# A bf16 scratch pair and an added DMA transpose on the sync queue, between the score gather and the late output-base copies

A Trainium2 kernel in raw Bass, reviewed for correctness before it was run.

## The reference

~~~python
import numpy as np
import jax
import jax.numpy as jnp
def _softmax(x, axis=-1):
    return jax.nn.softmax(x, axis=axis)
def _gelu(x):
    return jax.nn.gelu(x, approximate=True)
def _silu(x):
    return jax.nn.silu(x)
def _sigmoid(x):
    return jax.nn.sigmoid(x)
def _layernorm(x, axis=-1, eps=1e-05):
    m = jnp.mean(x, axis=axis, keepdims=True)
    v = jnp.var(x, axis=axis, keepdims=True)
    return (x - m) / jnp.sqrt(v + eps)
def _scatter_add(tgt, idx, src, axis=0):
    return tgt.at[idx].add(src)
def _segment_sum(src, seg, n):
    return jax.ops.segment_sum(src, seg, n)
kernel_name = 'mk_adaln_ffn_d1_seqx_r2_4e4282'
def setup_inputs(seed: int=0):
    np.random.seed(seed)
    _w = jnp.asarray
    def _rec_inputs():
        import jax
        import jax.numpy as jnp
        _rk = jax.random.key(seed)
        x = -0.0003929 + 0.9999 * jax.random.normal(jax.random.fold_in(_rk, 1), (8, 512, 512), jnp.float32)
        _lenS = 512 - jax.random.randint(jax.random.fold_in(_rk, 7), (8,), 0, max(1, 512 // 4) + 1, jnp.int32)
        _lenS2 = 512 - jax.random.randint(jax.random.fold_in(_rk, 8), (8,), 0, max(1, 512 // 4) + 1, jnp.int32)
        cond_256 = -0.0209273 + 1.04763 * jax.random.normal(jax.random.fold_in(_rk, 11), (8, 128), jnp.float32)
        return (x, cond_256)
    x, cond_256 = _rec_inputs()
    def _L0_cond_setup():
        import jax, jax.numpy as jnp
        import numpy as np
        EPS = 1e-08
        def hamilton(q1, q2):
            w1, x1, y1, z1 = (q1[..., i, :] for i in range(4))
            w2, x2, y2, z2 = (q2[..., i, :] for i in range(4))
            w = w1 * w2 - x1 * x2 - y1 * y2 - z1 * z2
            x = w1 * x2 + x1 * w2 + y1 * z2 - z1 * y2
            y = w1 * y2 - x1 * z2 + y1 * w2 + z1 * x2
            z = w1 * z2 + x1 * y2 - y1 * x2 + z1 * w2
            return jnp.stack([w, x, y, z], axis=-2)
        def _normalize(q):
            return q / jnp.sqrt(jnp.sum(q * q, axis=0, keepdims=True) + EPS)
        key = jax.random.key(seed)
        k1, k2, k3, k4 = jax.random.split(key, 4)
        B, T, d_model = (4, 2048, 512)
        quat_dim = d_model // 4
        x = jax.random.normal(k1, (B, T, d_model), dtype=jnp.float32)
        q_left = jax.random.normal(k2, (4, quat_dim), dtype=jnp.float32)
        q_right = jax.random.normal(k3, (4, quat_dim), dtype=jnp.float32)
        spectral_gate = jax.random.uniform(k4, (1, 1, 1, quat_dim), dtype=jnp.float32)
        return {'x': x, 'q_left': q_left, 'q_right': q_right, 'spectral_gate': spectral_gate}
    _L0_cond_all = _L0_cond_setup()
    _L0_cond_in = {k: v for k, v in _L0_cond_all.items() if k in ('q_right', 'spectral_gate')}
    del _L0_cond_all
    def _L0_ffn_setup():
        import math
        import jax, jax.numpy as jnp
        import numpy as np
        D_MODEL = 512
        NUM_EXPERTS = 8
        D_FF_EXPERT = max(64, int(D_MODEL * 4 * 0.25))
        THRESHOLD = 0.9
        CAP_FACTOR = 1.0
        INIT_STD = 0.02
        def _xmoe_route(probs):
            N, E = probs.shape
            order = jnp.argsort(-probs, axis=-1)
            p_sorted = jnp.take_along_axis(probs, order, axis=-1)
            csum = jnp.cumsum(p_sorted, axis=-1)
            reached = (csum >= THRESHOLD).at[:, -1].set(True)
            k_idx = jnp.argmax(reached, axis=-1)
            select_prefix = jnp.arange(E)[None, :] <= k_idx[:, None]
            rows = jnp.arange(N)[:, None]
            assign_mask = jnp.zeros((N, E), dtype=bool).at[rows, order].set(select_prefix)
            rank = jnp.arange(1, E + 1, dtype=probs.dtype)[None, :]
            R_sorted = jnp.where(select_prefix, p_sorted - rank, jnp.full_like(p_sorted, -1000000000.0))
            R = jnp.zeros((N, E), dtype=probs.dtype).at[rows, order].set(R_sorted)
            capacity = int(math.ceil(N / E) * CAP_FACTOR)
            C = min(capacity, N)
            tok_order = jnp.argsort(-R, axis=0)
            topC = tok_order[:C, :]
            keep = jnp.zeros((N, E), dtype=bool).at[topC, jnp.arange(E)[None, :]].set(True)
            final_mask = assign_mask & keep
            return jnp.where(final_mask, probs, jnp.zeros_like(probs))
        key = jax.random.key(seed)
        k_x, k_g, k_w1, k_w2 = jax.random.split(key, 4)
        B, T = (4, 1024)
        x = jax.random.normal(k_x, (B, T, D_MODEL), dtype=jnp.float32)
        bound = 1.0 / math.sqrt(D_MODEL)
        gate_w = jax.random.uniform(k_g, (NUM_EXPERTS, D_MODEL), minval=-bound, maxval=bound, dtype=jnp.float32)
        w1 = INIT_STD * jax.random.normal(k_w1, (NUM_EXPERTS, D_FF_EXPERT, D_MODEL), dtype=jnp.float32)
        w2 = INIT_STD * jax.random.normal(k_w2, (NUM_EXPERTS, D_MODEL, D_FF_EXPERT), dtype=jnp.float32)
        return {'x': x, 'gate_w': gate_w, 'w1': w1, 'w2': w2}
    _L0_ffn_all = _L0_ffn_setup()
    _L0_ffn_in = {k: v for k, v in _L0_ffn_all.items() if k in ('gate_w', 'w1', 'w2')}
    del _L0_ffn_all
    return {'x': x, 'cond_256': cond_256, 'L0_cond_q_right': _L0_cond_in['q_right'], 'L0_cond_spectral_gate': _L0_cond_in['spectral_gate'], 'L0_ffn_gate_w': _L0_ffn_in['gate_w'], 'L0_ffn_w1': _L0_ffn_in['w1'], 'L0_ffn_w2': _L0_ffn_in['w2']}
def reference(x, cond_256, L0_cond_q_right, L0_cond_spectral_gate, L0_ffn_gate_w, L0_ffn_w1, L0_ffn_w2):
    import jax
    import jax.numpy as jnp
    def _L0_cond_ref(x, q_left, q_right, spectral_gate):
        import jax, jax.numpy as jnp
        import numpy as np
        EPS = 1e-08
        def hamilton(q1, q2):
            w1, x1, y1, z1 = (q1[..., i, :] for i in range(4))
            w2, x2, y2, z2 = (q2[..., i, :] for i in range(4))
            w = w1 * w2 - x1 * x2 - y1 * y2 - z1 * z2
            x = w1 * x2 + x1 * w2 + y1 * z2 - z1 * y2
            y = w1 * y2 - x1 * z2 + y1 * w2 + z1 * x2
            z = w1 * z2 + x1 * y2 - y1 * x2 + z1 * w2
            return jnp.stack([w, x, y, z], axis=-2)
        def _normalize(q):
            return q / jnp.sqrt(jnp.sum(q * q, axis=0, keepdims=True) + EPS)
        B, T, d_model = x.shape
        quat_dim = d_model // 4
        x_quat = x.reshape(B, T, 4, quat_dim)
        x_spectral = jnp.fft.fft(x_quat, axis=1)
        x_filtered = jnp.fft.ifft(x_spectral * spectral_gate, axis=1).real.astype(x.dtype)
        q_left_n = _normalize(q_left)
        q_right_n = _normalize(q_right)
        conj_sign = jnp.array([1.0, -1.0, -1.0, -1.0], dtype=x.dtype)[:, None]
        q_right_conj = q_right_n * conj_sign
        x_right = hamilton(x_filtered, q_right_conj)
        x_rotated = hamilton(q_left_n, x_right)
        return x_rotated.reshape(B, T, d_model)
    def _L0_ffn_ref(x, gate_w, w1, w2):
        import math
        import jax, jax.numpy as jnp
        import numpy as np
        D_MODEL = 512
        NUM_EXPERTS = 8
        D_FF_EXPERT = max(64, int(D_MODEL * 4 * 0.25))
        THRESHOLD = 0.9
        CAP_FACTOR = 1.0
        INIT_STD = 0.02
        def _xmoe_route(probs):
            N, E = probs.shape
            order = jnp.argsort(-probs, axis=-1)
            p_sorted = jnp.take_along_axis(probs, order, axis=-1)
            csum = jnp.cumsum(p_sorted, axis=-1)
            reached = (csum >= THRESHOLD).at[:, -1].set(True)
            k_idx = jnp.argmax(reached, axis=-1)
            select_prefix = jnp.arange(E)[None, :] <= k_idx[:, None]
            rows = jnp.arange(N)[:, None]
            assign_mask = jnp.zeros((N, E), dtype=bool).at[rows, order].set(select_prefix)
            rank = jnp.arange(1, E + 1, dtype=probs.dtype)[None, :]
            R_sorted = jnp.where(select_prefix, p_sorted - rank, jnp.full_like(p_sorted, -1000000000.0))
            R = jnp.zeros((N, E), dtype=probs.dtype).at[rows, order].set(R_sorted)
            capacity = int(math.ceil(N / E) * CAP_FACTOR)
            C = min(capacity, N)
            tok_order = jnp.argsort(-R, axis=0)
            topC = tok_order[:C, :]
            keep = jnp.zeros((N, E), dtype=bool).at[topC, jnp.arange(E)[None, :]].set(True)
            final_mask = assign_mask & keep
            return jnp.where(final_mask, probs, jnp.zeros_like(probs))
        B, T, D = x.shape
        N = B * T
        xf = x.reshape(N, D)
        probs = jax.nn.softmax(xf @ gate_w.T, axis=-1)
        scores_sel = _xmoe_route(probs)
        h = jax.nn.gelu(jnp.einsum('nd,efd->enf', xf, w1), approximate=False)
        y_e = jnp.einsum('enf,edf->end', h, w2)
        y = jnp.einsum('ne,end->nd', scores_sel, y_e)
        return y.reshape(B, T, D)
    x = x + _L0_ffn_ref(_L0_cond_ref(x, cond_256, L0_cond_q_right, L0_cond_spectral_gate), L0_ffn_gate_w, L0_ffn_w1, L0_ffn_w2)
    return x
_drawn_inputs = setup_inputs
def setup_inputs(seed=0):
    import zlib
    import numpy as np
    out = dict(_drawn_inputs(seed))
    spreads = {}
    factors = {'cond_256': 7.649,
     'L0_cond_q_right': 7.571,
     'L0_cond_spectral_gate': 8.0,
     'L0_ffn_gate_w': 8.0,
     'L0_ffn_w1': 7.603,
     'L0_ffn_w2': 7.558}
    for name, (base, spread) in spreads.items():
        noise = np.random.default_rng([zlib.crc32(name.encode()), seed]).standard_normal(out[name].shape)
        drawn = base * np.exp(spread * noise) if base else spread * noise
        out[name] = jnp.asarray(drawn.astype(out[name].dtype))
    for name, factor in factors.items():
        out[name] = (out[name] * factor).astype(out[name].dtype)
    return out
~~~

## The kernel before

This version passed the check below.

Parts that the change does not touch are left out, as marked.

~~~python
import numpy as np
from contextlib import ExitStack
import concourse.bass as bass
from concourse import mybir
FP32 = mybir.dt.float32
F32R = mybir.dt.float32r
FP16 = mybir.dt.float16
U32 = mybir.dt.uint32
I32 = mybir.dt.int32
ALU = mybir.AluOpType
ACT = mybir.ActivationFunctionType
AX = mybir.AxisListType
P = 128
B, T_SEQ, D = 8, 512, 512
N = B * T_SEQ
NT = N // P
E, F = 8, 512
CAP = N // E
C4 = D // P
F4 = F // P
S4 = CAP // P
LAST = E - 1
TG = 512
NG = N // TG
TPG = TG // P
CHUNKS = ((0, 8), (8, 16), (16, 24), (24, 32))
GW = 32
XRING = 4
KV, KA = 4, 3
KT = KV + KA
ROUNDS = 7
TC = P // E
NR = NT + 1
ZW = 3 * E
UNASSIGNED = 16.0
SPARE = CAP
EARLY = 7 * N // 8
NEPS = 1e-8
THRESHOLD = 0.9
KEY_ULP = 2.0 ** -23
ABOVE = 2.0 ** -24 * (1 + 2.0 ** -20)
G8, G9 = 2.0 ** -8, 2.0 ** -9
WIDTH, WIDTH1 = 0.25, 0.125
BINS = ([(0.0, 0.0 - G9)] + [(31 * k * G8, 31 * k * G8 - G9) for k in range(1, 8)]
        + [(1.25, 1.5 - G9), (447 * G8, 447 * G8 - G9), (2.25, 682 * G8), (745 * G8, 745 * G8 - G9), (3.375, 3.75 - G9),
           (4.375, 1228 * G8), (5.375, 1493 * G8), (6.375, 1755 * G8), (7.375, 2015 * G8), (8.5, 8.5 - WIDTH)])
TL = len(BINS) - 1
SPLIT = 1.25
NL = TL * E
def table(*columns):
    spans, at = {}, 0
    for name, width in columns:
        spans[name] = (at, at + width)
        at += width
    return spans, at
CF, NCF = table(("ident", P))
CG, NCG = table(("sel", E), ("slot", S4), ("start", KT), ("need", KT), ("step", ROUNDS * KT), ("offset", ROUNDS * KT),
                ("tops", NL))
CA, NCA = table(("same", P), ("ones", P), ("levels", NL))
CH, NCH = table(("iota", CAP), ("chunks", P), ("lower", P), ("diff", P), ("shift", P), ("nwrap", P), ("wrap", P),
                ("rowbase", 2))
QA, QB, QG = 13, 29, 45
QS = QG + E * C4
NQ = QS + 32
SA = [[1, -1, -1, -1], [1, 1, -1, 1], [1, 1, 1, -1], [1, -1, 1, 1]]
SB = [[1, 1, 1, 1], [-1, 1, -1, 1], [-1, 1, 1, -1], [-1, -1, 1, 1]]
def build(nc, xt_d, x_d, small_d, w1_d, w2_d, cf_d, cg_d, ca_d, ch_d, out_d):
    probs_d = nc.dram_tensor("probs_scratch", (N * ZW, 1), FP32, kind="Internal").ap()
    ctx = ExitStack()
    with ctx:
        ctx.enter_context(nc.allow_low_precision(reason="counts up to 256 are exact in float16"))
        def sb(name, shape, dt=FP32):
            return ctx.enter_context(nc.sbuf_tensor(name, shape, dt))
        def sem(name):
            return ctx.enter_context(nc.semaphore(name))
        cf = sb("cf", [P, NCF])
        cg = sb("cg", [P, NCG])
        ca = sb("ca", [P, NCA], FP16)
        ch = sb("ch", [P, NCH], FP16)
        small = sb("small", [P, NQ])
        cfv = lambda k: cf[:, CF[k][0]:CF[k][1]]
        cgv = lambda k: cg[:, CG[k][0]:CG[k][1]]
        cav = lambda k: ca[:, CA[k][0]:CA[k][1]]
        chv = lambda k: ch[:, CH[k][0]:CH[k][1]]
        sq = sb("sq", [P, 12])
        nrm = sb("nrm", [P, 12])
        facA = sb("facA", [P, 4, 4])
        facB = sb("facB", [P, 4, 4])
        ham = sb("ham", [P, 4, 4, 4])
        rot = sb("rot", [P, 4, 4])
        gprod = sb("gprod", [P, C4, E, C4])
        gfold = sb("gfold", [P, C4, GW])
        region = sb("region", [P, XRING * C4 * TG])
        xt = region[:, :].rearrange("p (r c n) -> p r c n", r=XRING, c=C4)
        probs = sb("probs", [P, NT, ZW])
        key = sb("key", [P, NT, E])
        cent = sb("cent", [P, 2, TPG * 2, E])
        key16 = sb("key16", [P, TPG * 2, E], FP16)
        rmax = sb("rmax", [P, 2, TPG * 2])
        rsum = sb("rsum", [P, 2, TPG * 2])
        csum = sb("csum", [P, TPG * 2, E])
        left = sb("left", [P, TPG * 2, E])
        below = sb("below", [P, NL])
        top = sb("top", [P, 1])
        keys = sb("keys", [P, N // TC])
        hits = region[:, 0:KT * N // TC // 2].bitcast(FP16).rearrange("p (k n) -> p k n", k=KT)
        base = sb("base", [P, 2, KT])
        thr = sb("thr", [P, 2, KT])
        nxt = sb("nxt", [P, KT])
        cnt = sb("cnt", [P, 2, KT], FP16)
        passed = sb("passed", [P, KT])
        best = sb("best", [P, 1])
        edge = sb("edge", [P, 2])
        scale = sb("scale", [P, 3])
        tb = sb("tb", [P, E])
        mask = sb("mask", [P, E, 2, NT], FP16)
        seg = sb("seg", [P, E * 2 * NT], FP16)
        incl = sb("incl", [P, E, 2, NT], FP16)
        rows = sb("rows", [P, E, 2, NR], FP16)
        begin = sb("begin", [P, E, 2])
        after = [sb(f"after{i}", [P, 2, CAP], FP16) for i in range(2)]
        before_slot = sb("before_slot", [P, S4, NT], FP16)
        tabf = sb("tabf", [P, S4])
        tabg = sb("tabg", [P, S4])
        tabx = sb("tabx", [P, S4])
        scat = sb("scat", [P, E, S4], U32)
        gath = sb("gath", [P, E, S4], U32)
        pidx = sb("pidx", [P, E, S4], U32)
        w1raw = sb("w1raw", [P, 2, C4, F])
        w2raw = sb("w2raw", [P, F4, D])
        w1rot = sb("w1rot", [P, C4, F])
        w1h = [sb(f"w1h{i}", [P, C4, F], F32R) for i in range(2)]
        w1l = [sb(f"w1l{i}", [P, C4, F], F32R) for i in range(2)]
        w2h = [sb(f"w2h{i}", [P, F4, D], F32R) for i in range(2)]
        w2l = [sb(f"w2l{i}", [P, F4, D], F32R) for i in range(2)]
        xg = [sb("xg", [P, S4, D])[:, :, :], region[:, 0:S4 * D].rearrange("p (s d) -> p s d", s=S4)]
        xh = sb("xh", [P, C4, CAP], F32R)
        xl = sb("xl", [P, C4, CAP], F32R)
        hf = sb("hf", [P, 2, CAP])
        hh = sb("hh", [P, F4, CAP], F32R)
        hl = sb("hl", [P, F4, CAP], F32R)
        score = sb("score", [P, 2, S4])
        ysb = sb("ysb", [P, S4, D])
        warm = sb("warm", [P, 1])
        ahead = xg[0][:, 0, :].bitcast(FP16)[:, 0:2 * TPG * 2 * E * (E - 1)].rearrange("p (b t e k) -> p b t e k", b=2, e=E, k=E - 1)
        mass = xg[0][:, 1, 0:TPG * 2 * E * (E - 1)].rearrange("p (t e k) -> p t e k", e=E, k=E - 1)
        lev = [sb("lev", [P, TPG * 2, NL], FP16)[:, :, :],
               xg[0][:, 2:4, :].rearrange("p s d -> p (s d)").bitcast(FP16)[:, 0:TPG * 2 * NL].rearrange("p (t l) -> p t l", l=NL)]
        parts = hf[:, :, 0:P]
        diag = ysb[:, :, :].rearrange("p s d -> p (s d)").rearrange("p (q c) -> p q c", c=P)
        bank = [ctx.enter_context(nc.psum_tensor(f"bank{i}", [P, 512], FP32)) for i in range(8)]
        xbank, hbank, ybank = bank[0:2], bank[2:4], bank[4:6]
        vbank = bank[6][:, 0:S4 * NR].rearrange("p (s r) -> p s r", r=NR)
        x0bank = lambda s: bank[(0, 1, 4, 5)[s]][:, :].rearrange("p (c n) -> p c n", c=C4)
        pbank, lbank, rbank, nbank = bank[1:3], [bank[0], bank[3]], bank[4:6], bank[7]
        fbank, kbank, cbank, obank, dbank = [bank[i] for i in (0, 3, 4, 5)], bank[6], bank[1:3], bank[3], bank[7]
        HALF = CAP // 2
        halved = lambda a, n: a[:, 2 * (n % 2):2 * (n % 2) + 2, HALF * (n // 2):HALF * (n // 2 + 1)]
        tiled = lambda a, e, n: halved(a, n) if e == 0 else a[:, n, :]
        paired = lambda a, e: a.rearrange("p (f n) -> p f n", f=2) if e == 0 else a
        starts_of = lambda n, e0, e1: (obank[:, 0:2 * (e1 - e0)] if n == 0 else
                                       dbank[:, 512 - 2 * (e1 - e0):512]).rearrange("p (e m) -> p e m", m=2)
        small_in, cf_in, cg_in, ca_in, ch_in = (sem(n) for n in ("small_in", "cf_in", "cg_in", "ca_in", "ch_in"))
        xt_in = [sem(f"xt_in{i}") for i in range(XRING)]
        w1_in = [sem(f"w1_in{i}") for i in range(2)]
        w2_in = sem("w2_in")
        out_base, probs_out = sem("out_base"), sem("probs_out")
        squares, roots = sem("squares"), sem("roots")
        rot_ready, diag_ready, fold_mm = sem("rot_ready"), sem("diag_ready"), sem("fold_mm")
        gate_folded, parts_mm, parts_ev, logits_mm = sem("gate_folded"), sem("parts_mm"), sem("parts_ev"), sem("logits_mm")
        dve_step, blank_ready = sem("dve_step"), sem("blank_ready")
        centred, exped, prob_ready = sem("centred"), sem("exped"), sem("prob_ready")
        ahead_ready, rank_mm = sem("ahead_ready"), sem("rank_mm")
        lev_ready, lev_mm = sem("lev_ready"), sem("lev_mm")
        key_ready, key_mm = sem("key_ready"), sem("key_mm")
        thr_ready, cnt_v, cnt_a, cnt_mm = sem("thr_ready"), sem("cnt_v"), sem("cnt_a"), sem("cnt_mm")
        base_ready, tb_mm = sem("base_ready"), sem("tb_mm")
        incl_ready, off_mm, rows_mm, rows_ready, begin_ready = (
            sem(n) for n in ("incl_ready", "off_mm", "rows_mm", "rows_ready", "begin_ready"))
        after_ready, v_mm, gath_ready, slots_ready = (sem(n) for n in ("after_ready", "v_mm", "gath_ready", "slots_ready"))
        xg_in = [[sem(f"xg_in{b}{i}") for i in range(S4)] for b in range(2)]
        score_in = [sem(f"score_in{i}") for i in range(2)]
        xt_mm, x_hi, x_lo = sem("xt_mm"), sem("x_hi"), sem("x_lo")
        w1_term, w1_rot, w1_hi, w1_lo = sem("w1_term"), sem("w1_rot"), sem("w1_hi"), sem("w1_lo")
        w2_hi, w2_lo = sem("w2_hi"), sem("w2_lo")
        h_mm, h_act, h_hi, h_lo = sem("h_mm"), sem("h_act"), sem("h_hi"), sem("h_lo")
        y_mm, y_ev = sem("y_mm"), sem("y_ev")
        added = [sem(f"added{i}") for i in range(S4)]
        block = ctx.enter_context(nc.Block())
        @block.sync
        def _(sp):
            sp.dma_start(small[:, :], small_d).then_inc(small_in, 16)
            def load_x(g):
                if g >= XRING:
                    sp.wait_ge(parts_mm, g - XRING + 1)
                sp.dma_start(xt[:, g % XRING], xt_d[g]).then_inc(xt_in[g % XRING], 16)
            def load_w1(e):
                if e >= 2:
                    sp.wait_ge(w1_rot, C4 * (e - 1))
                sp.dma_start(w1raw[:, e % 2], w1_d[e]).then_inc(w1_in[e % 2], 16)
            def load_w2(e):
                if e >= 1:
                    sp.wait_ge(w2_lo, e)
                if e == 1:
                    sp.wait_ge(xt_mm, S4)
                sp.dma_start(w2raw[:, :, :], w2_d[e]).then_inc(w2_in, 16)
            load_x(0)
            sp.dma_start(cf[:, :], cf_d).then_inc(cf_in, 16)
            load_x(1)
            sp.dma_start(ca[:, :], ca_d).then_inc(ca_in, 16)
            for g in range(2, NG):
                load_x(g)
            sp.dma_start(cg[:, :], cg_d).then_inc(cg_in, 16)
            sp.dma_start(ch[:, :], ch_d).then_inc(ch_in, 16)
            load_w1(0)
            load_w1(1)
            load_w2(0)
            sp.dma_start(out_d[0:EARLY, :], x_d[0:EARLY, :]).then_inc(out_base, 16)
            sp.wait_ge(prob_ready, len(CHUNKS))
            sp.dma_start(probs_d.rearrange("(p n) o -> p (n o)", p=P),
                         probs[:, :, :].rearrange("p t e -> p (t e)")).then_inc(probs_out, 16)
            sp.wait_ge(score_in[0], 16 * S4)
            sp.dma_start(out_d[EARLY:N, :], x_d[EARLY:N, :]).then_inc(out_base, 16)
            sp.dma_start(out_d[N:N + SPARE, :], x_d[0:SPARE, :]).then_inc(out_base, 16)
            for e in range(1, E):
                load_w2(e)
                if e + 1 < E:
                    load_w1(e + 1)
            for s in range(S4):
                sp.wait_ge(added[s], 16 * E)
        @block.gpsimd
        def _(pool):
            nc.gpsimd.memset(after[0][:, 0, :], 0.0).then_inc(blank_ready, 1)
            def gather_x(e):
                pool.wait_ge(gath_ready, e + 1)
                if e >= 2:
                    pool.wait_ge(xt_mm, C4 * (e - 1))
                for s in range(S4):
                    pool.indirect_dma_start(xg[e % 2][:, s, :], None, x_d,
                                            bass.IndirectOffsetOnAxis(gath[:, e, s:s + 1], 0)).then_inc(xg_in[e % 2][s], 16)
            def gather_scores(e):
                pool.wait_ge(slots_ready, e + 1)
                if e >= 2:
                    pool.wait_ge(y_ev, S4 * (e - 1))
                for s in range(S4):
                    pool.indirect_dma_start(score[:, e % 2, s:s + 1], None, probs_d,
                                            bass.IndirectOffsetOnAxis(pidx[:, e, s:s + 1], 0)).then_inc(score_in[e % 2], 16)
            def scatter(e, s):
                if 1 <= e < LAST and s == 0:
                    for k in range(S4):
                        pool.wait_ge(added[k], 16 * e)
                pool.wait_ge(y_ev, S4 * e + s + 1)
                pool.indirect_dma_start(out_d, bass.IndirectOffsetOnAxis(scat[:, e, s:s + 1], 0), ysb[:, s, :], None,
                                        compute_op=ALU.add if e < LAST else ALU.bypass).then_inc(added[s], 16)
            def gather_sums():
                pool.wait_ge(xt_mm, C4 * LAST)
                for k in range(S4):
                    pool.wait_ge(added[k], 16 * LAST)
                for s in range(S4):
                    pool.indirect_dma_start(xg[E % 2][:, s, :], None, out_d,
                                            bass.IndirectOffsetOnAxis(scat[:, LAST, s:s + 1], 0)).then_inc(xg_in[E % 2][s], 16)
            gather_x(0)
            gather_x(1)
            pool.wait_ge(probs_out, 16)
            gather_scores(0)
            for e in range(E):
                if e == LAST:
                    gather_sums()
                if e + 2 < E:
                    gather_x(e + 2)
                if e == 0:
                    pool.wait_ge(out_base, 48)
                for s in range(S4):
                    scatter(e, s)
                if e + 1 < E:
                    gather_scores(e + 1)
        @block.scalar
        def _(act):
            act.wait_ge(squares, 1)
            nc.scalar.activation(nrm[:, 4:6], nrm[:, 2:4], ACT.Sqrt).then_inc(roots, 1)
            def w1_first(e, j):
                if j == 0:
                    act.wait_ge(w1_in[e % 2], 16 * (e // 2 + 1))
                    act.wait_ge(w1_lo, C4 * e)
                nc.scalar.activation(w1rot[:, j, :], w1raw[:, e % 2, 0, :], ACT.Copy, scale=rot[:, j, 0:1]).then_inc(w1_term, 1)
            def w1_high(e, j):
                act.wait_ge(w1_rot, C4 * e + j + 1)
                if e >= 2:
                    act.wait_ge(h_mm, F4 * (e - 1))
                nc.scalar.activation(w1h[e % 2][:, j, :], w1rot[:, j, :], ACT.Copy).then_inc(w1_hi, 1)
            def w2_high(e):
                act.wait_ge(w2_in, 16 * (e + 1))
                if e >= 2:
                    act.wait_ge(y_mm, S4 * (e - 1))
                nc.scalar.activation(w2h[e % 2][:, :, :], w2raw[:, :, :], ACT.Copy).then_inc(w2_hi, 1)
            def x_high(e, j):
                act.wait_ge(xt_mm, C4 * e + j + 1)
                nc.scalar.activation(xh[:, j, :], xbank[j % 2][:, :], ACT.Copy).then_inc(x_hi, 1)
            def x_high0(s):
                act.wait_ge(xt_mm, s + 1)
                nc.scalar.activation(xh[:, :, s * P:(s + 1) * P], x0bank(s), ACT.Copy).then_inc(x_hi, 1)
            def hidden(e, f):
                n = F4 * e + f
                act.wait_ge(h_mm, n + 1)
                if n >= 2:
                    act.wait_ge(h_lo, n - 1)
                nc.scalar.activation(hf[:, n % 2, :], hbank[n % 2][:, :], ACT.Gelu).then_inc(h_act, 1)
                act.wait_ge(h_act, n + 1)
                if e >= 1:
                    act.wait_ge(y_mm, S4 * e)
                nc.scalar.activation(tiled(hh, e, f), paired(hf[:, n % 2, :], e), ACT.Copy).then_inc(h_hi, 1)
            def y_out(e, s):
                n = S4 * e + s
                act.wait_ge(y_mm, n + 1)
                if s == 0:
                    act.wait_ge(score_in[e % 2], 16 * S4 * (e // 2 + 1))
                if e >= 1:
                    act.wait_ge(added[s], 16 * e)
                nc.scalar.activation(ysb[:, s, :], ybank[n % 2][:, :], ACT.Copy,
                                     scale=score[:, e % 2, s:s + 1]).then_inc(y_ev, 1)
            nc.scalar.activation(warm[:, :], small[:, 0:1], ACT.Exp)
            def diagonal(j):
                if j == 0:
                    act.wait_ge(rot_ready, 1)
                    act.wait_ge(cf_in, 16)
                for i in range(C4):
                    last = nc.scalar.activation(diag[:, j * C4 + i, :], cfv("ident"), ACT.Copy, scale=rot[:, j, i:i + 1])
                last.then_inc(diag_ready, 1)
            def part_out(g):
                act.wait_ge(parts_mm, g + 1)
                if g >= 2:
                    act.wait_ge(logits_mm, g - 1)
                nc.scalar.activation(parts[:, g % 2, :], pbank[g % 2][:, 0:P], ACT.Copy).then_inc(parts_ev, 1)
            def exp(c):
                act.wait_ge(centred, c + 1)
                nc.scalar.activation(cent[:, c % 2], cent[:, c % 2], ACT.Exp).then_inc(exped, 1)
            def w1_folded(j):
                act.wait_ge(fold_mm, j + 1)
                nc.scalar.activation(w1rot[:, j, :], fbank[j][:, :], ACT.Copy).then_inc(w1_rot, 1)
            def rows_out(n, e0, e1):
                act.wait_ge(rows_mm, n + 1)
                w = e1 - e0
                nc.scalar.activation(rows[:, e0:e1, :, 0:NT],
                                     dbank[:, 0:2 * w * NT].rearrange("p (e m t) -> p e m t", m=2, t=NT),
                                     ACT.Copy).then_inc(rows_ready, 1)
                if n == 1:
                    nc.scalar.activation(begin[:, e0:e1], starts_of(n, e0, e1), ACT.Copy).then_inc(begin_ready, 1)
            g = 0
            for c, (_, hi) in enumerate(CHUNKS):
                while g < hi // TPG:
                    if g < C4:
                        diagonal(g)
                    part_out(g)
                    g += 1
                exp(c)
            for r in range(ROUNDS):
                act.wait_ge(thr_ready, r + 1)
                if r >= 2:
                    act.wait_ge(cnt_mm, r - 1)
                for k in range(KV, KT):
                    last = nc.scalar.activation(hits[:, k, :], keys[:, :], ACT.Sign, bias=thr[:, r % 2, k:k + 1],
                                                accum_out=cnt[:, r % 2, k:k + 1])
                last.then_inc(cnt_a, 1)
                if r % 2 == 1:
                    w1_folded(r // 2)
                elif r >= 2:
                    w1_high(0, r // 2 - 1)
            w1_folded(3)
            w1_high(0, 3)
            rows_out(0, 0, 2)
            w2_high(0)
            nc.scalar.activation(warm[:, :], cfv("ident")[:, 0:1], ACT.Gelu)
            x_high0(0)
            x_high0(1)
            rows_out(1, 2, E)
            x_high0(2)
            w1_first(1, 0)
            for e in range(E):
                more = e + 1 < E
                hidden(e, 0)
                if e == 0:
                    x_high0(3)
                if more:
                    w1_first(e + 1, 1)
                hidden(e, 1)
                if more:
                    w1_high(e + 1, 0)
                hidden(e, 2)
                if more:
                    w1_high(e + 1, 1)
                    w1_first(e + 1, 2)
                hidden(e, 3)
                if more:
                    x_high(e + 1, 0)
                    x_high(e + 1, 1)
                    w1_first(e + 1, 3)
                    w1_high(e + 1, 2)
                    y_out(e, 0)
                    x_high(e + 1, 2)
                    x_high(e + 1, 3)
                    w1_high(e + 1, 3)
                    y_out(e, 1)
                    w2_high(e + 1)
                    y_out(e, 2)
                    if e + 2 < E:
                        w1_first(e + 2, 0)
                    y_out(e, 3)
        @block.vector
        def _(dve):
            steps = [0]
            def then(ins):
                steps[0] += 1
                ins.then_inc(dve_step, 1)
                dve.wait_ge(dve_step, steps[0])
            def rotate_w1(e, j):
                dst = w1rot[:, j, :]
                dve.wait_ge(w1_term, C4 * (e - 1) + j + 1)
                for i in range(1, C4):
                    ins = nc.vector.scalar_tensor_tensor(dst, w1raw[:, e % 2, i, :], rot[:, j, i:i + 1], dst,
                                                         ALU.mult, ALU.add)
                    if i < C4 - 1:
                        then(ins)
                ins.then_inc(w1_rot, 1)
# ... lines 424 to 659 left out
        def _(pe):
# ... lines 661 to 687 left out
            def keep_clock(n, spare, blank=None):
                at, row = (cav("ones"), chv("iota")) if blank is None else (blank[:, 0:P], blank)
                for _ in range(n):
                    nc.tensor.matmul(spare[:, :], at, row, start=True, stop=True)
            def split_product(dst, ah, al, bh, bl, first, last):
                nc.tensor.matmul(dst, ah, bh, start=first, stop=False)
# ... lines 694 to 789 left out
            for c in range(len(CHUNKS)):
                gate(2 * c)
                if c == 0:
                    pe.wait_ge(cf_in, 16)
                if c >= 2:
                    count_levels(c - 2)
# ... lines 796 to 822 left out
            for r in range(ROUNDS):
# ... lines 824 to 826 left out
                nc.tensor.matmul(cbank[r % 2][:, 0:KT], chv("chunks"), cnt[:, r % 2, :],
                                 start=True, stop=True).then_inc(cnt_mm, 1)
            keep_clock(2, nbank)
            pe.wait_ge(base_ready, 1)
            nc.tensor.matmul(kbank[:, 0:E], edge[:, 1:2].to_broadcast([P, P]), cgv("sel"),
                             start=True, stop=True).then_inc(tb_mm, 1)
            keep_clock(5, nbank)
            def count_before(n, e0, e1):
# ... lines 835 to 837 left out
                ends = incl[:, e0:e1, :, NT - 1]
                nc.tensor.matmul(starts_out, chv("lower"), ends, start=True, stop=False)
                nc.tensor.matmul(starts_out[:, :, 1], cav("ones"), ends[:, :, 0], start=False, stop=True).then_inc(off_mm, 1)
                steps_out = dbank[:, 0:2 * w * NT].rearrange("p (e m t) -> p e m t", m=2, t=NT)
                ends = incl[:, e0:e1, :, NT - 1:NT].to_broadcast([P, w, 2, NT])
                nc.tensor.matmul(steps_out, chv("diff"), incl[:, e0:e1], start=True, stop=False)
                nc.tensor.matmul(steps_out, chv("shift"), ends, start=False, stop=False)
                nc.tensor.matmul(steps_out[:, :, 1, :], chv("nwrap"), incl[:, e0:e1, 0, :], start=False, stop=False)
                nc.tensor.matmul(steps_out[:, :, 1, :], chv("wrap"), ends[:, :, 0, :],
                                 start=False, stop=True).then_inc(rows_mm, 1)
            pe.wait_ge(w1_rot, C4)
            count_before(0, 0, 2)
# ... lines 850 to 919 left out
def kernel(x, cond_256, L0_cond_q_right, L0_cond_spectral_gate, L0_ffn_gate_w, L0_ffn_w1, L0_ffn_w2):
# ... lines 921 to 936 left out
    for name, a in (("xt", xt), ("x", rows), ("small", small), ("w1", w1), ("w2", w2), ("cf", cf), ("cg", cg), ("ca", ca), ("ch", ch)):
        arrays[f"in_{name}"] = a
        aps.append(nc.dram_tensor(f"in_{name}", a.shape, mybir.dt.from_np(a.dtype), kind="ExternalInput").ap())
    out = nc.dram_tensor("out", (N + SPARE, D), FP32, kind="ExternalOutput").ap()
# ... lines 941 to 944 left out
~~~

## The change

The change adds two 128×128 bf16 SBUF tensors and one crossbar DMA transpose from the first into the second. The transpose is issued from the sync engine after expert 0's scores have been gathered and before the remaining rows of `x` are copied to `out`. It uses the existing `cf_in` semaphore for its completion, and the rest of the pipeline keeps its order.

~~~diff
--- before.py
+++ after.py
@@ -110,8 +110,10 @@
         cnt = sb("cnt", [P, 2, KT], FP16)
         passed = sb("passed", [P, KT])
         best = sb("best", [P, 1])
         edge = sb("edge", [P, 2])
+        tra = sb("tra", [P, 128], mybir.dt.bfloat16)
+        trb = sb("trb", [P, 128], mybir.dt.bfloat16)
         scale = sb("scale", [P, 3])
         tb = sb("tb", [P, E])
         mask = sb("mask", [P, E, 2, NT], FP16)
         seg = sb("seg", [P, E * 2 * NT], FP16)
@@ -219,8 +221,9 @@
             sp.wait_ge(prob_ready, len(CHUNKS))
             sp.dma_start(probs_d.rearrange("(p n) o -> p (n o)", p=P),
                          probs[:, :, :].rearrange("p t e -> p (t e)")).then_inc(probs_out, 16)
             sp.wait_ge(score_in[0], 16 * S4)
+            sp.dma_start(trb[:, :], tra[:, :], transpose=True).then_inc(cf_in, 16)
             sp.dma_start(out_d[EARLY:N, :], x_d[EARLY:N, :]).then_inc(out_base, 16)
             sp.dma_start(out_d[N:N + SPARE, :], x_d[0:SPARE, :]).then_inc(out_base, 16)
             for e in range(1, E):
                 load_w2(e)
~~~

## The check

The check is the build for the chip, then a run in the instruction-level simulator with its race detector on. The run must end, and the outputs must be finite and agree with the reference within bounds. The ways it can end:

A. it passes
B. a data race: two accesses to the same memory (SBUF, PSUM or DRAM) that nothing orders, a PSUM bank conflict among them
C. a semaphore race: a wait that different increments can meet, or an increment or clear that is not ordered with a wait and can change what the wait sees
D. deadlock or hang: instructions wait on each other for ever, whether the build finds the cycle, the simulator stops, or the run times out
E. NaN or inf turns up in an output or on the way
F. wrong values: finite, but they differ from the reference by more than the check allows
G. a read of memory that was never written or still holds another tile's data, or an access out of bounds
H. the build refuses the kernel: no space, an operand or instruction that the hardware rules do not allow, or a check of the builder such as low-precision accumulation
I. the chip stops the program with an error

## The review, before the run

The change adds `tra`, `trb` and one instruction: `sp.dma_start(trb[:, :], tra[:, :], transpose=True).then_inc(cf_in, 16)`.

**Source contents (highest risk).** `tra` is declared with `sb("tra", [P, 128], mybir.dt.bfloat16)`. The diff contains no memset, DMA or engine write to it. The name is new, so no omitted unchanged line can write it, and it is not a view of `region` or another live tensor. All 128 × 128 elements are therefore unwritten when the transpose reads them, and the simulator holds NaN there.

`trb` is never read, so NaN cannot reach `out`. The question is whether the run rejects the read itself. The existing code takes care here. `nc.gpsimd.memset(after[0][:, 0, :], 0.0).then_inc(blank_ready, 1)` provides a zeroed row, and `keep_clock` has a `blank` operand for matmuls into a spare bank. The spare rows of `out_d` are also initialised before any scatter accumulates into them. Both fit an environment in which unwritten operands are not tolerated even when the result is dead. No line closes this suspicion.

**Semaphore `cf_in`.** It previously received one increment of 16, and now it reaches 32. The visible waits are `act.wait_ge(cf_in, 16)` in `diagonal(0)` and `pe.wait_ge(cf_in, 16)` at `c == 0`.
- SP issues the transpose only after `sp.wait_ge(prob_ready, len(CHUNKS))` and `sp.wait_ge(score_in[0], 16 * S4)`, which is 64 from four gathers.
- Those gathers follow `probs_out`, which follows all four probability chunks.
- The chunks need ACT's exponentials, which come after the diagonals, and PE's later gate work, which comes after its `cf_in` wait.
- Both visible waits have therefore passed before the second increment can start. A wait in the omitted lines is a small residual risk.

**Other counts.** `out_base` still collects 3 × 16 = 48 for `pool.wait_ge(out_base, 48)`. `score_in`, `added` and `w2_in` are unchanged. No instruction waits for the transpose, so it adds no dependency cycle. SP continues to the output copies.

**Races.** `tra` and `trb` are separate allocations with no other accessor. The output copies touch DRAM only. The concurrent `indirect_dma_start` calls are plain gathers or accumulating scatters on different buffers. The transpose touches no PSUM.

**Crossbar hazard.** The Trainium skill's "DMA: Bandwidth & Descriptors" page warns about two transposing streams in flight together, and says a transpose beside ordinary DMAs needs nothing. This is the only transpose visible, and the Pool gathers do not transpose. The kernel shows no remote traffic either.

**Operand rules.** The same page asks for an HWDGE queue, an SBUF destination, a 2-byte dtype, a partition count that is a multiple of 16 and 32-byte alignment. SP, bf16 and 128 × 128 satisfy the first four.

Alignment depends on the allocator. Tightly packed, the tensors up to `edge` end at byte 46,828, which is 12 modulo 32. With 32-byte padding `tra` is aligned. This leaves some chance of a refusal.

**Space.** The declared tensors come to about 209,612 bytes per partition before the change. Two tensors of 256 bytes raise that to about 210,124, against roughly 212,992 usable. A few hundred bytes of padding still fit.

**Numerics.** Nothing downstream reads `trb`, so the arithmetic is unchanged. Wrong finite values are unlikely.

The place that deserves the least trust is the source operand `tra[:, :]`: a full-tile read with no writer anywhere. If the simulator treats a DMA as an unchecked byte move, the version passes. If it checks the source, the run stops at this instruction.

Chances: A 30%, B 3%, C 5%, D 2%, E 16%, F 1%, G 35%, H 7%, I 1%.

Forecast: G

## The result

The version read memory that it had not written, or went out of bounds.

~~~text
RuntimeError: Attempt to read data for sbuf tensor tra (id: 38) accessed memory that's uninitialized
~~~

## The repair

A later version passed the same check. Against the failing version:

~~~diff
--- before.py
+++ after.py
@@ -105,20 +105,19 @@
         keys = sb("keys", [P, N // TC])
         hits = region[:, 0:KT * N // TC // 2].bitcast(FP16).rearrange("p (k n) -> p k n", k=KT)
         base = sb("base", [P, 2, KT])
         thr = sb("thr", [P, 2, KT])
         nxt = sb("nxt", [P, KT])
         cnt = sb("cnt", [P, 2, KT], FP16)
         passed = sb("passed", [P, KT])
         best = sb("best", [P, 1])
         edge = sb("edge", [P, 2])
-        tra = sb("tra", [P, 128], mybir.dt.bfloat16)
-        trb = sb("trb", [P, 128], mybir.dt.bfloat16)
+        trb = sb("trb", [P, 128], FP16)
         scale = sb("scale", [P, 3])
         tb = sb("tb", [P, E])
         mask = sb("mask", [P, E, 2, NT], FP16)
         seg = sb("seg", [P, E * 2 * NT], FP16)
         incl = sb("incl", [P, E, 2, NT], FP16)
         rows = sb("rows", [P, E, 2, NR], FP16)
         begin = sb("begin", [P, E, 2])
         after = [sb(f"after{i}", [P, 2, CAP], FP16) for i in range(2)]
         before_slot = sb("before_slot", [P, S4, NT], FP16)
@@ -216,19 +215,20 @@
             sp.dma_start(ch[:, :], ch_d).then_inc(ch_in, 16)
             load_w1(0)
             load_w1(1)
             load_w2(0)
             sp.dma_start(out_d[0:EARLY, :], x_d[0:EARLY, :]).then_inc(out_base, 16)
             sp.wait_ge(prob_ready, len(CHUNKS))
             sp.dma_start(probs_d.rearrange("(p n) o -> p (n o)", p=P),
                          probs[:, :, :].rearrange("p t e -> p (t e)")).then_inc(probs_out, 16)
             sp.wait_ge(score_in[0], 16 * S4)
-            sp.dma_start(trb[:, :], tra[:, :], transpose=True).then_inc(cf_in, 16)
+            sp.wait_ge(slots_ready, 1)
+            sp.dma_start(trb[:, :], seg[:, 0:128], transpose=True).then_inc(cf_in, 16)
             sp.dma_start(out_d[EARLY:N, :], x_d[EARLY:N, :]).then_inc(out_base, 16)
             sp.dma_start(out_d[N:N + SPARE, :], x_d[0:SPARE, :]).then_inc(out_base, 16)
             for e in range(1, E):
                 load_w2(e)
                 if e + 1 < E:
                     load_w1(e + 1)
             for s in range(S4):
                 sp.wait_ge(added[s], 16 * E)
         @block.gpsimd
~~~

## Which parts matter

Each of these was run through the same check:

- only the part of the repair at lines 225 to 225 (from `sp.dma_start(trb[:, :], tra[:, :], transpose=True).then_inc(cf_in, 16)`) of the failing version: was refused by the build ("AssertionError: assertion failed: out_dtype == in_dtype /   line 945, in kernel: build(nc, *aps, out) /   line 192, in build: @block.sync")

## Why

**The fault.** The change declares `tra = sb("tra", [P, 128], mybir.dt.bfloat16)` and adds one use of it: `sp.dma_start(trb[:, :], tra[:, :], transpose=True).then_inc(cf_in, 16)`. Nothing writes `tra`. The name is new in this diff, the diff contains no memset, DMA or engine output that targets it, and it is not a view of another tensor. The omitted lines are unchanged, so they cannot name it.

**How the message comes about.** SP passes `sp.wait_ge(prob_ready, len(CHUNKS))` and then `sp.wait_ge(score_in[0], 16 * S4)`, which is 64. It then issues the transpose, which reads all 128 × 128 elements of `tra`. The simulator tracks never-written memory and stops there, naming `tra` as "uninitialized". The two waits order the transpose after the score gathers, but no wait could help, because there is no writer to wait for.

**What the repair does.** It deletes `tra` and transposes `seg[:, 0:128]` instead. `seg` is `sb("seg", [P, E * 2 * NT], FP16)`, which is 8 × 2 × 32 = 512 columns, so the slice is in bounds. The repaired version passed the race detector and the uninitialised-read check, so the slice had been written by then and its write is ordered before the read. The writes to `seg` themselves are in lines left out.

**Which lines matter.** The new source operand removes the fault. It cannot stand alone. The part at line 225, run with `trb` still bf16, was refused with `assertion failed: out_dtype == in_dtype`, because `seg` is FP16. So `trb = sb("trb", [P, 128], FP16)` is needed as a consequence of the new source. It does not cure the uninitialised read. Deleting the `tra` declaration is tidying once nothing reads it.

The added `sp.wait_ge(slots_ready, 1)` looks redundant in time. In `gather_scores(0)`, Pool executes `pool.wait_ge(slots_ready, e + 1)`, which is a wait for 1, before the four gathers that raise `score_in[0]` to 64.

The next user of `score_in[0]` is `gather_scores(2)`. It comes after expert 0's scatters, and those need `pool.wait_ge(out_base, 48)`. SP supplies the last 32 of that 48 only after the transpose has been issued. So when SP sees 64, `slots_ready` has already reached 1. A version without the added wait was not run, so whether the race detector would accept it is not settled.

**Cure or silence.** The undefined read is really gone: the operand now holds written data. The transpose is still dead work, since no printed line reads `trb`, and in the failing version no omitted line could. Deleting the transpose and both declarations would restore the version that passed. Writing `tra` first and making SP wait on that write would also supply an operand (not run).

## On a chip

Probably only the checker objects: the transpose would move whatever bytes lie in `tra` into `trb`, and nothing reads `trb`, so `out` would not depend on them. This rests on the code; no chip run is shown, and no skill page says that a chip rejects a read of unwritten SBUF.

## The review in hindsight

The review was right, and it placed the fault exactly. The deciding step was the search for a writer: "The diff contains no memset, DMA or engine write to it", together with the point that a new name cannot be written by unchanged lines left out of view. It then separated two questions, whether NaN could reach `out` and whether the read itself would be refused, and so preferred G to E.

Its closing doubt, "If the simulator treats a DMA as an unchecked byte move, the version passes", kept A at 30%. The run answers that for this DMA transpose: its source was checked although its destination is dead.

The argument from `blank_ready` and the spare output rows was only circumstantial. The missing writer was enough to establish the fault; whether the read would be refused still depended on the simulator checking a DMA's source. The hedges over alignment and space came to nothing, since the failing version got past the build.

## What to carry to other kernels

When a change adds a buffer and an instruction that reads it, find the line that writes it before looking at the waits; ordering cannot help an operand that has no writer. A dead destination does not excuse the read: here the simulator checked the DMA transpose's source although nothing uses the result. When the source of a DMA transpose is replaced, compare the dtypes of both ends, because the build here refused an FP16 source with a bf16 destination.
